# A change to a kernel

A Trainium2 kernel in raw Bass. Each change is traced through the code before it is run; then its result is given, and at the end why.

## The inputs

From the reference program:

~~~python
kernel_name = 'mk_macaron_d2_jaxref_r8_f7df9a'
~~~

The reference program's inputs, by name, type and shape:

~~~text
L0_attn_x: float32 [2, 1024, 256]
L0_attn_ln1_g: float32 [256]
L0_attn_ln1_b: float32 [256]
L0_attn_ln2_g: float32 [256]
L0_attn_ln2_b: float32 [256]
L0_attn_tm_decay: float32 [256]
L0_attn_tm_first: float32 [256]
L0_attn_tm_mk: float32 [1, 1, 256]
L0_attn_tm_mv: float32 [1, 1, 256]
L0_attn_tm_mr: float32 [1, 1, 256]
L0_attn_Wk: float32 [256, 256]
L0_attn_Wv: float32 [256, 256]
L0_attn_Wr: float32 [256, 256]
L0_attn_Wo: float32 [256, 256]
L0_attn_cm_mk: float32 [1, 1, 256]
L0_attn_cm_mr: float32 [1, 1, 256]
L0_attn_Wkey: float32 [1024, 256]
L0_attn_Wval: float32 [256, 1024]
L0_attn_Wcr: float32 [256, 256]
L0_ffn_gate_w: float32 [256, 8]
L0_ffn_w_gate: float32 [8, 256, 176]
L0_ffn_w_up: float32 [8, 256, 176]
L0_ffn_w_down: float32 [8, 176, 256]
L0_ffn_sw_gate: float32 [256, 352]
L0_ffn_sw_up: float32 [256, 352]
L0_ffn_sw_down: float32 [352, 256]
L1_attn_W_in: float32 [768, 256]
L1_attn_b_in: float32 [768]
L1_attn_W_out: float32 [256, 256]
L1_attn_b_out: float32 [256]
L1_ffn_gate_w: float32 [256, 32]
L1_ffn_wg: float32 [32, 256, 96]
L1_ffn_wu: float32 [32, 256, 96]
L1_ffn_wd: float32 [32, 96, 256]
L1_ffn_sg: float32 [256, 192]
L1_ffn_su: float32 [256, 192]
L1_ffn_sd: float32 [192, 256]
~~~

## The kernel

This version passes the check below. Parts that the changes do not touch are left out, as marked.

~~~python
import math
from contextlib import ExitStack
import concourse.bass as bass
from concourse import mybir
F32 = mybir.dt.float32
F32R = mybir.dt.float32r
I32 = mybir.dt.int32
ACT = mybir.ActivationFunctionType
ALU = mybir.AluOpType
AX = mybir.AxisListType
P = 128
D = 256
KD = D // P
BATCH, SEQ = 2, 1024
NTOK = BATCH * SEQ
BT = 512
NB = NTOK // BT
NT = BT // P
TT = NTOK // P
ST = SEQ // P
# ... lines 21 to 25 left out
LAG = 2
# ... lines 27 to 39 left out
LY = [Layer(8, 2, 176, 2), Layer(32, 6, 96, 1)]
# ... lines 41 to 43 left out
SH0, SH1 = 3, 2
# ... lines 45 to 47 left out
HID = 8
SQW = KD * D
VEC = ["ln1_g", "ln1_b", "ln2_g", "ln2_b", "tm_first", "tm_mk", "tm_mv", "tm_mr", "cm_mk", "cm_mr"]
VCOL = {n: KD * i for i, n in enumerate(VEC)}
# ... lines 52 to 61 left out
def chunk_table():
    table, runs, group, prods = [], {}, [0], [0]
    def add(key, kind, f, b, n, banks):
        first = len(table)
        for c in range(n):
            if kind != "c":
                prods[0] += 1
            table.append(Chunk(len(table), kind, f, b, c, n, banks[c % len(banks)], group[0], prods[0]))
        runs[key] = (table[first:], group[0])
# ... lines 71 to 82 stand in the diff
            add(("s", f, b), "s1", f, b, SH1, (2,) if f == 2 else (2, 6))
    return table, runs
# ... lines 85 to 94 stand in the diff
        size = 4
        for n in shape[1:]:
            size *= n
        if at is None:
            at = place[0]
            place[0] += 32 * -(-size // 32)
        return nc.alloc_sbuf_tensor_at(name, shape, dt, offset=at)
    def area(at):
        upto = [at]
        def inside(name, shape, dt):
            n = 4 * math.prod(shape[1:])
# ... lines 106 to 109 left out
    with ExitStack() as ctx:
# ... lines 111 to 126 left out
        mask = sb("mask", [P, NT, 32], F32R)
# ... lines 128 to 147 left out
        XT = sb("XT", [P, TT, D], F32)
        xnt = sb("xnt", [P, TT, D], F32)
        w_at = place[0]
        W0S = sb("W0S", [P, SH0 * 2 * CW0], F32R)
        WSQ = sb("WSQ", [P, 5 * SQW], F32)
        WH = sb("WH", [P, HID * 2 * SQW], F32R)
# ... lines 154 to 178 left out
        XA = inside("XA", [P, 2, NT, D], F32)
# ... lines 180 to 235 left out
        ps = ctx.enter_context(nc.psum_tensor("ps", [P, 8, BT], F32))
        YB, A_BANK, B_BANK = 0, 4, 6
# ... lines 238 to 243 left out
        def up_bank(f, q):
            return A_BANK if twofold(f, q) and q % 2 else TGU
        def down_bank(f, q):
            if f < 2:
                return TY
            return A_BANK + 1 if twofold(f, q) and q % 2 else 3
        S_of = {"s0": S0, "c": S0, "s1": S1}
        HL_of = {"s0": HL0, "c": HL0, "s1": HL1}
        def halves(ch):
            if ch.kind == "s0":
# ... lines 254 to 269 left out
        def tiles_of(b):
            return slice(b * NT, (b + 1) * NT)
        consts_in, consts_ready, raw_in = sem("consts_in"), sem("consts_ready"), sem("raw_in")
        x_landed = [sem(f"x_landed{b}") for b in range(NB)]
        raw_landed = [sem(f"raw_landed{i}") for i in range(SH0)]
# ... lines 275 to 280 left out
        g_used, out_sent, dv = sem("g_used"), sem("out_sent"), sem("dv")
        class NormSems:
            def __init__(self, name):
                self.var, self.inv, self.scale = sem(name + "_var"), sem(name + "_inv"), sem(name + "_scale")
                self.rows, self.turned = sem(name + "_rows"), sem(name + "_turned")
                self.hi, self.lo = sem(name + "_hi"), sem(name + "_lo")
        F_NORM = [NormSems(f"nf{f}") for f in range(4)]
        T1_NORM, T2_NORM, AT_NORM = NormSems("nt1"), NormSems("nt2"), NormSems("nat")
        class RouteSems:
            def __init__(self):
                self.logits = sem("rt_logits")
                self.zed = sem("rt_zed")
                self.score = sem("rt_score")
                self.mask = sem("rt_mask")
                self.ranked = sem("rt_ranked")
                self.slots = sem("rt_slots")
# ... lines 297 to 300 left out
        class ChunkSems:
            def __init__(self):
                self.gu = sem("ck_gu")
                self.silu = sem("ck_silu")
                self.prod = sem("ck_prod")
# ... lines 306 to 308 left out
                self.sum = sem("ck_sum")
        class TileSems:
            def __init__(self):
# ... lines 312 to 314 left out
                self.silu = sem("tl_silu")
# ... lines 316 to 369 left out
        RT, CK, TL, A0, A1 = RouteSems(), ChunkSems(), TileSems(), Mix0Sems(), AttnSems()
# ... lines 371 to 382 left out
        def _(sp):
# ... lines 384 to 386 left out
            for b in range(NB):
                sp.dma_start(XT[:, tiles_of(b), :], x_blocks[b]).then_inc(x_landed[b], 16)
# ... lines 389 to 395 left out
            rows, left = NTOK, LY[0].ROWS
            while left:
                n = min(rows, left)
# ... lines 399 to 430 left out
            sp.wait_ge(CK.gu, RUN["c", 3][0][-1].i + 1)
            sp.wait_ge(CK.gu, RUN["s", 1, 1][0][-1].i + 1)
            sp.wait_ge(F_NORM[1].lo, 2)
            sp.wait_ge(RT.logits, 4 + 2)
            sp.dma_start(W0E[:], w0e).then_inc(w0e_in, 16)
            sp.wait_ge(CK.sum, GROUP["c", 3] + 1)
            def next_weights(i):
                if i == 1:
                    sp.wait_ge(CK.sum, GROUP["s", 1, 3] + 1)
                    sp.wait_ge(RT.logits, 4 + 4)
# ... lines 441 to 448 left out
            def attention_weights(i):
                if i == 3:
                    sp.wait_ge(CK.sum, GROUP["s", 2, 3] + 1)
# ... lines 452 to 454 left out
            sp.wait_ge(CK.sum, GROUP["s", 3, 3] + 1)
            tiles(3)
            for t in range(TT):
                sp.wait_ge(g_used, GATHER0[3] + (t + 1) * LY[1].K)
                sp.dma_start(out[t * P:(t + 1) * P], XT[:, t, :]).then_inc(out_sent, 16)
            sp.wait_ge(out_sent, 16 * TT)
        @block.gpsimd
        def _(pool):
# ... lines 463 to 473 left out
            def inverse(norm, b):
                pool.wait_ge(norm.var, b + 1)
                power(rs[:, 1, tiles_of(b)], rs[:, 0, tiles_of(b)], NT).then_inc(norm.inv, 1)
# ... lines 477 to 480 left out
            def scatter_tile(f, t):
# ... lines 482 to 485 left out
                if t % NT == 0:
                    pool.wait_ge(RT.slots, NB * f + b + 1)
                    pool.wait_ge(F_NORM[f].rows, NT * (b + 1))
                for k in range(ly.K):
                    nc.gpsimd.indirect_dma_start(xd[f // 2][:, :], bass.IndirectOffsetOnAxis(ap=slot_of[:, t, k:k + 1], axis=0),
                                                 xnt[:, t, :], None).then_inc(scattered[f], 16)
            def scatter(f, b):
                for t in range(b * NT, (b + 1) * NT):
                    scatter_tile(f, t)
# ... lines 495 to 504 left out
            inverse(F_NORM[0], 0)
            inverse(F_NORM[0], 1)
            shared_weights(0)
            inverse(F_NORM[0], 2)
            shared_weights(1)
            inverse(F_NORM[0], 3)
            shared_weights(2)
            for b in range(NB):
                scatter(0, b)
            pool.wait_ge(wa_in, 16 * HID)
# ... lines 515 to 523 left out
            for s in range(STAGES):
                b1, b2, n, r = s, s - 1, s - 3, s - 4
                if 0 <= b2 < NB:
                    inverse(T2_NORM, b2)
# ... lines 528 to 532 left out
                if 0 <= n < NB:
                    inverse(F_NORM[1], n)
                if 0 <= b2 < NB:
                    pool.wait_ge(A0.aff2, b2 + 1)
                    if b1 < NB:
                        pool.wait_ge(A0.mv, b1 + 1)
                    else:
                        pool.wait_ge(A0.crm, b2)
                    difference(b2, 1, A0.dl2)
                    pool.wait_ge(T2_NORM.rows, NT * (b2 + 1))
                    pool.wait_ge(A0.xa, b2 + 1)
                    nc.gpsimd.tensor_tensor(XT[:, tiles_of(b2), :], XT[:, tiles_of(b2), :], XA[:, b2 % 2], ALU.add).then_inc(A0.xx, 1)
                if b1 + 1 < NB:
# ... lines 546 to 551 stand in the diff
                    inverse(F_NORM[2], t // NT)
            scatter_tile(2, 0)
            gather(1, 10)
            scatter_tile(2, 1)
            gather(1, 11)
            gather(1, 12)
            scatter_tile(2, 2)
            for t in range(13, TT):
                gather(1, t)
            for t in range(3, TT):
                scatter_tile(2, t)
            for t in range(TT):
                gather(2, t)
                if t in (5, 9, 13):
                    inverse(AT_NORM, (t - 5) // 4)
            for b in range(NB):
                scatter(3, b)
# ... lines 569 to 571 left out
        def _(pe):
            mm = nc.tensor.matmul
            def turn(norm, b, src, bank):
                pe.wait_ge(norm.rows, NT * (b + 1))
                for k in range(KD):
                    for a in range(NT):
                        last = nc.tensor.transpose(ps[:, bank + k, a * P:(a + 1) * P], src[:, b * NT + a, k * P:(k + 1) * P], ident[:, :])
                last.then_inc(norm.turned, 1)
            def logits(f, b, bank):
                ly = LAYER[f]
                pe.wait_ge(F_NORM[f].lo, b + 1)
                for a in range(NT):
                    terms = [(x, g, k) for x, g in ((0, 0), (0, 1), (1, 0)) for k in range(KD)]
                    for i, (x, g, k) in enumerate(terms):
                        last = mm(ps[:, bank, a * ly.E:(a + 1) * ly.E], XH[f, b][:, x, k, a * P:(a + 1) * P], gsplit[f // 2][:, g, k, :],
                                  start=(i == 0), stop=(i == len(terms) - 1))
                last.then_inc(RT.logits, 1)
            def rank(f, b, bank):
                E = LAYER[f].E
                pe.wait_ge(RT.mask, NB * f + b + 1)
                now, nxt = prefix[b % 2], prefix[(b + 1) % 2]
                ranks = ps[:, bank, 0:NT * E].rearrange("p (t e) -> p t e", t=NT)
                mm(ranks, tri[:, :], mask[:, :, 0:E], start=True, stop=False)
                mm(ranks, ones, now[:, :, 0:E], start=False, stop=True)
                half = lambda n: half_page[:, :].broadcast_to([P, n])
                upto = ps[:, bank, NT * E:(2 * NT - 1) * E].rearrange("p (t e) -> p t e", t=NT - 1)
                mm(upto, ones, now[:, 1:NT, 0:E], start=True, stop=False)
                mm(ps[:, bank, NT * E:(2 * NT - 1) * E], ones, half((NT - 1) * E), start=False, stop=True)
                mm(ps[:, bank, (2 * NT - 1) * E:2 * NT * E], ones, nxt[:, 0, 0:E], start=True, stop=False)
                mm(ps[:, bank, (2 * NT - 1) * E:2 * NT * E], ones, half(E), start=False, stop=True).then_inc(RT.ranked, 1)
# ... lines 602 to 604 left out
            def gate_up(ch, ahead):
# ... lines 606 to 610 left out
                else:
                    if ch.first:
                        pe.wait_ge(w_ready, SPLIT0 if ch.kind == "s0" else SPLIT2)
                    pe.wait_ge(F_NORM[ch.f].lo, ch.b + 1)
                    x = XH[ch.f, ch.b]
                for old in ahead:
                    if old.kind == "c":
                        pe.wait_ge(CK.silu, old.i + 1)
                    else:
                        pe.wait_ge(CK.prod, old.prods)
                gate, up, _ = halves(ch)
                for u, w in enumerate((gate, up)):
# ... lines 623 to 625 left out
                    for i, (l, r) in enumerate(terms):
                        last = mm(ps[0:ch.H, ch.bank + u, :], l, r, start=(i == 0), stop=(i == len(terms) - 1))
                last.then_inc(CK.gu, 1)
            def down(ch):
                if ch.first:
                    pe.wait_ge(CK.sum, ch.group)
                    for h in range(2):
                        mm(ps[:, YB + h, :], one[64:P, 0:1].broadcast_to([64, P]), tri[64:P, 0:64].unsqueeze(1).broadcast_to([64, 8, 64]), start=True, stop=False)
                pe.wait_ge(CK.lo, ch.i + 1)
                w = halves(ch)[2]
                for a in range(NT):
                    for i, (ph, pw) in enumerate(((0, 0), (0, 1), (1, 0))):
                        last = mm(ps[:, YB + a // 2, (a % 2) * D:(a % 2 + 1) * D], HL_of[ch.kind][0:ch.H, ph, ch.i % 2, a * P:(a + 1) * P], w[pw],
                                  start=False, stop=(ch.last and i == 2 and a % 2 == 1))
                last.then_inc(CK.down, 1)
# ... lines 641 to 646 left out
            def shared(f, b):
                chunks = RUN["s", f, b][0]
                for i, ch in enumerate(chunks):
# ... lines 650 to 738 left out
            def first_prepare():
                chunks = [ch for b in range(NB) for ch in RUN["s", 0, b][0]]
                def turned(b):
                    if b:
                        pe.wait_ge(F_NORM[0].hi, b)
                    turn(F_NORM[0], b, xnt, B_BANK)
                def first_logits(b):
                    pe.wait_ge(F_NORM[0].hi, b + 1)
                    if b:
                        pe.wait_ge(RT.zed, b)
                    E = LY[0].E
                    x = XP[b]
                    for a in range(NT):
                        for k in range(KD):
                            last = mm(ps[:, A_BANK, a * E:(a + 1) * E], x[:, k, a * P:(a + 1) * P], graw[0][:, k, :], start=(k == 0), stop=(k == KD - 1))
                    last.then_inc(RT.logits, 1)
                def ranked(b):
                    if b:
                        pe.wait_ge(RT.slots, b)
                    rank(0, b, A_BANK + 1)
                def chunk(k):
                    if k == SH0:
                        pe.wait_ge(RT.zed, NB)
                        pe.wait_ge(RT.slots, NB)
# ... lines 763 to 779 left out
                for k in range(2, len(chunks)):
                    chunk(k)
                    if k == 5:
                        expert_row(0, B_BANK)
                for ch in chunks[-2:]:
                    down(ch)
            def route_turn(b):
                if b:
                    pe.wait_ge(RT.score, NB * 2 + b)
                turn(F_NORM[2], b, xnt, TURN2)
            def route_logits(b):
# ... lines 791 to 795 left out
                last.then_inc(RT.logits, 1)
            def route_rank(b):
                if b:
                    pe.wait_ge(RT.slots, NB * 2 + b)
                rank(2, b, ROUTE)
# ... lines 801 to 808 left out
            def prepare2():
# ... lines 810 to 819 left out
                pe.wait_ge(RT.slots, NB * 2 + NB)
                expert_row(2, A_BANK)
            def project(b, i, src, done, ready):
                pe.wait_ge(ready, b + 1)
                for m in range(KD):
                    for k in range(KD):
                        last = mm(ps[:, A_BANK + m, :], square(i, k, m * P, P), src[:, k, :], start=(k == 0), stop=(k == KD - 1))
# ... lines 827 to 834 left out
            def mixing():
                stream = []
                def step(ch):
                    gate_up(ch, taken_over(ch))
                    stream.append(ch)
                def lagging(lag):
                    while len(stream) > lag:
                        down(stream.pop(0))
                for s in range(STAGES):
                    b1, b2, n, r = s, s - 1, s - 3, s - 4
                    chunks = stage_chunks(s)
                    t1, t2, nn, rr = b1 < NB, 0 <= b2 < NB, 0 <= n < NB, 0 <= r < NB
                    for j in range(max(8, len(chunks))):
                        if j < len(chunks):
                            step(chunks[j])
                        if j == 0 and t1:
# ... lines 851 to 853 left out
                                pe.wait_ge(A0.xa, b1)
                            turn(T1_NORM, b1, xnt, A_BANK)
                        if j == 1 and t2:
                            if b2 > 0:
                                pe.wait_ge(A0.sr, b2)
                            turn(T2_NORM, b2, xnt, B_BANK)
                        if j == 3 and t1:
                            pe.wait_ge(A0.aff1, b1 + 1)
                            project(b1, WK, M[0], A0.pk, A0.mk)
# ... lines 863 to 870 stand in the diff
                            pe.wait_ge(A0.kw, b1 + 1)
                            project(b1, WR, M[1], A0.pr, A0.mr)
                        if j == 5 and nn:
                            if rr:
                                pe.wait_ge(RT.slots, NB + r + 1)
                            if t2:
                                pe.wait_ge(A0.aff2, b2 + 1)
                            pe.wait_ge(A0.sr, min(b2, NB))
                            turn(F_NORM[1], n, xnt, B_BANK)
                        if j == 5 and t1:
                            pe.wait_ge(A0.sg, b1 + 1)
                            project(b1, WV, M[0], A0.pv, A0.mv)
                        if j == 6 and nn:
                            logits(1, n, B_BANK)
                        if j == 6 and t1:
                            to_rows(b1, WO, M[1], A0.po, A0.wm, A_BANK)
                        if j == 7 and t2:
                            if nn:
                                pe.wait_ge(RT.zed, NB + n + 1)
                            else:
# ... lines 891 to 897 stand in the diff
                    g = 2 * s + j
                    bank = n % 4
                    if n >= 4:
                        A1.used(pe, s, n - 4)
                    elif s:
                        pe.wait_ge(A1.add, n + 1)
                    else:
                        pe.wait_ge((TL.xT, TL.hid, TL.hT, TL.y)[n], PAIR0[3])
                    if name == "ss":
                        pe.wait_ge(A1.squares, g + 1)
# ... lines 908 to 910 left out
                    elif name == "rn":
# ... lines 912 to 933 left out
            def logits_of(b):
                pe.wait_ge(F_NORM[3].hi, b + 1)
                E = LY[1].E
                if b:
                    pe.wait_ge(RT.score, NB * 3 + b)
                for a in range(NT):
                    for k in range(KD):
                        last = mm(ps[:, A_BANK + 1, a * E:(a + 1) * E], X32[:, k, a * P:(a + 1) * P], graw[1][:, k, :], start=(k == 0), stop=(k == KD - 1))
                last.then_inc(RT.logits, 1)
            def next_turn(b):
                if b:
                    pe.wait_ge(F_NORM[3].lo, b)
                turn(F_NORM[3], b, xnt, B_BANK)
            def next_rank(b):
                if b:
                    pe.wait_ge(RT.slots, NB * 3 + b)
                rank(3, b, A_BANK)
            def first_turns(i):
                if i == 44:
                    turn(AT_NORM, 0, xnt, B_BANK)
                if i == 55:
                    pe.wait_ge(AT_NORM.hi, 1)
                    turn(AT_NORM, 1, xnt, B_BANK)
            def window():
# ... lines 958 to 960 left out
                turn(AT_NORM, 2, xnt, B_BANK)
# ... lines 962 to 973 left out
                turn(AT_NORM, 3, xnt, B_BANK)
# ... lines 975 to 986 left out
                pe.wait_ge(RT.slots, NB * 3 + NB)
                expert_row(3, A_BANK)
# ... lines 989 to 991 left out
            pe.wait_ge(CK.sum, GROUP["s", 0, 3] + 1)
# ... lines 993 to 995 left out
            pe.wait_ge(RT.slots, NB + NB)
            expert_row(1, A_BANK)
            pe.wait_ge(CK.sum, GROUP["s", 1, 3] + 1)
# ... lines 999 to 1001 left out
            pe.wait_ge(CK.sum, GROUP["s", 2, 3] + 1)
            tiles(2, first_turns)
            window()
            pe.wait_ge(CK.sum, GROUP["s", 3, 3] + 1)
            tiles(3)
        @block.scalar
        def _(act):
# ... lines 1009 to 1012 left out
            def rows(norm, b, src):
                act.wait_ge(norm.scale, b + 1)
                for a in range(NT):
                    t = b * NT + a
                    fn(xnt[:, t, :], src[:, a, :], ACT.Identity, bias=rs[:, 2, t:t + 1], scale=rs[:, 1, t:t + 1]).then_inc(norm.rows, 1)
            def high(f, b, bank):
                act.wait_ge(F_NORM[f].turned, b + 1)
                fn(XH[f, b][:, 0], ps[:, bank:bank + 2, :], ACT.Copy).then_inc(F_NORM[f].hi, 1)
            def score(f, b, bank):
                E = LAYER[f].E
                if f < 2:
                    act.wait_ge(RT.zed, NB * f + b + 1)
                    fn(sc[:, tiles_of(b), 0:E], sc[:, tiles_of(b), 0:E], ACT.Exp).then_inc(RT.score, 1)
                else:
                    act.wait_ge(RT.logits, NB * f + b + 1)
                    fn(sc[:, tiles_of(b), 0:E], ps[:, bank, 0:NT * E].rearrange("p (t e) -> p t e", t=NT), ACT.Sigmoid).then_inc(RT.score, 1)
            def silu(ch):
                act.wait_ge(CK.gu, ch.i + 1)
                if ch.i >= 2:
                    act.wait_ge(CK.lo, ch.i - 1)
                fn(S_of[ch.kind][0:ch.H, ch.i % 2, :], ps[0:ch.H, ch.bank, :], ACT.Silu).then_inc(CK.silu, 1)
            def hidden(ch):
                if ch.kind == "c":
                    act.wait_ge(CK.silu, ch.i + 1)
                else:
                    act.wait_ge(CK.prod, ch.prods)
                if ch.i >= 2:
                    act.wait_ge(CK.down, ch.i - 1)
                fn(HL_of[ch.kind][0:ch.H, 0, ch.i % 2, :], S_of[ch.kind][0:ch.H, ch.i % 2, :], ACT.Copy).then_inc(CK.hi, 1)
            def shared(f, b):
                chunks = RUN["s", f, b][0]
                for i, ch in enumerate(chunks):
                    silu(ch)
                    if i:
                        hidden(chunks[i - 1])
                hidden(chunks[-1])
            def first_prepare():
                chunks = [ch for b in range(NB) for ch in RUN["s", 0, b][0]]
                def normed(b):
                    rows(F_NORM[0], b, XT[:, tiles_of(b), :])
                def plain(b):
                    act.wait_ge(F_NORM[0].turned, b + 1)
                    fn(XP[b][:, :, :], ps[:, B_BANK:B_BANK + 2, :], ACT.Copy).then_inc(F_NORM[0].hi, 1)
# ... lines 1056 to 1058 left out
                def chunk(k):
                    silu(chunks[k])
                    if k:
                        hidden(chunks[k - 1])
# ... lines 1063 to 1066 left out
                score(0, 0, A_BANK)
                plain(1)
                normed(3)
                score(0, 1, A_BANK)
                plain(2)
                split_high(0)
                score(0, 2, A_BANK)
                plain(3)
                split_high(1)
                score(0, 3, A_BANK)
# ... lines 1077 to 1082 left out
                hidden(chunks[-1])
            def routed_rows(b):
                rows(F_NORM[2], b, XT[:, tiles_of(b), :])
# ... lines 1086 to 1088 left out
            def route_split(b):
                act.wait_ge(F_NORM[2].hi, b + 1)
                if b >= 2:
                    act.wait_ge(CK.gu, RUN["s", 2, b - 2][0][-1].i + 1)
# ... lines 1093 to 1096 left out
            def route_beside(i):
                if i in (12, 16):
                    routed_rows(i // 4 - 3)
                if i in (13, 17):
                    score(2, i // 4 - 3, TURN2)
            def prepare2():
# ... lines 1103 to 1105 left out
                score(2, 2, TURN2)
# ... lines 1107 to 1115 left out
                score(2, 3, TURN2)
# ... lines 1117 to 1121 left out
            def tiles(f, beside=None, between=None):
# ... lines 1123 to 1137 left out
                def gate(q):
# ... lines 1139 to 1147 left out
                    fn(hid[:, q % 2, 0:m, 0:ly.H], src, ACT.Silu).then_inc(TL.silu, 1)
# ... lines 1149 to 1165 left out
            def lead_rows(b):
# ... lines 1167 to 1169 left out
                for a in range(NT):
                    t = b * NT + a
                    fn(XA[:, b % 2, a, :], XT[:, t, :], ACT.Identity, bias=lead[:, 4, a:a + 1], scale=lead[:, 2, a:a + 1])
                    fn(xnt[:, t, :], XT[:, t, :], ACT.Identity, bias=lead[:, 5, a:a + 1], scale=lead[:, 3, a:a + 1]).then_inc(T1_NORM.rows, 1)
# ... lines 1174 to 1185 left out
            def mixing():
                stream = []
                sent_upto(act, PAIR0[1])
                lead_rows(0)
                for s in range(STAGES):
                    b1, b2, n, r = s, s - 1, s - 3, s - 4
                    chunks = stage_chunks(s)
                    t1, t2, nn, rr = b1 < NB, 0 <= b2 < NB, 0 <= n < NB, 0 <= r < NB
                    for j in range(max(8, len(chunks))):
                        if j < len(chunks):
                            silu(chunks[j])
                        if stream:
                            hidden(stream.pop(0))
                        if j < len(chunks):
                            stream.append(chunks[j])
                        if j == 0 and 0 <= b2 - 1 < NB:
                            act.wait_ge(A0.psr, b2)
                            if b2 - 1 >= 2:
                                act.wait_ge(CK.sum, GROUP["c", b2 - 3] + 1)
                            fn(SR[:, (b2 - 1) % 2].rearrange("p a d -> p (a d)"), ps[:, B_BANK:B_BANK + 2, :].rearrange("p a n -> p (a n)"),
                               ACT.Tanh, scale=0.5).then_inc(A0.sr, 1)
                        if j == 0 and rr:
                            score(1, r, B_BANK)
                        if j == 0 and t2:
                            rows(T2_NORM, b2, XA[:, b2 % 2])
                        if j == 1 and t1:
                            affine(T1_NORM, b1, 0, "ln1_g", "ln1_b", A_BANK, A0.mv, A0.aff1)
                        if j == 2 and t2:
                            affine(T2_NORM, b2, 1, "ln2_g", "ln2_b", B_BANK, A0.crm, A0.aff2)
                        if j == 3 and t1:
# ... lines 1216 to 1218 left out
                            for k in range(KD):
                                last = fn(KW[:, k, :], ps[:, A_BANK + k, :], ACT.Identity, bias=col("tm_first", k))
                            last.then_inc(A0.kw, 1)
                        if j == 3 and nn:
                            rows(F_NORM[1], n, XT[:, tiles_of(n), :])
                        if j == 4 and t1:
                            act.wait_ge(A0.pr, b1 + 1)
                            fn(SG[:, :, :], ps[:, A_BANK:A_BANK + 2, :], ACT.Tanh, scale=0.5).then_inc(A0.sg, 1)
                            act.wait_ge(A0.narg, b1 + 1)
                            fn(KW[:, :, :], Tm[:, :, :], ACT.Exp, scale=-1.0)
                            fn(Tm[:, :, :], Tm[:, :, :], ACT.Exp).then_inc(A0.ex, 1)
                        if j == 5 and t2:
                            act.wait_ge(A0.ckm, b2 + 1)
                            if b2 >= 2:
                                act.wait_ge(CK.gu, RUN["c", b2 - 2][0][-1].i + 1)
                            fn(OPC[b2 % 2][:, 0], M[2][:, :, :], ACT.Copy).then_inc(T2_NORM.hi, 1)
                        if j == 5 and nn:
# ... lines 1236 to 1241 stand in the diff
                act.wait_ge(AT_NORM.turned, b + 1)
                if b >= 2:
                    A1.ready(act, b - 2, "v2")
                fn(XF[:, b % 2], ps[:, bank:bank + 2, :], ACT.Copy).then_inc(AT_NORM.hi, 1)
            def first_turns(i):
                if i == 40:
                    rows(AT_NORM, 0, XT[:, tiles_of(0), :])
                if i == 46:
                    flipped(0, B_BANK)
                if i == 52:
                    rows(AT_NORM, 1, XT[:, tiles_of(1), :])
                if i == 57:
                    flipped(1, B_BANK)
# ... lines 1255 to 1272 left out
            def plain(b):
                act.wait_ge(F_NORM[3].turned, b + 1)
                if b:
                    act.wait_ge(RT.logits, NB * 3 + b)
                fn(X32[:, :, :], ps[:, B_BANK:B_BANK + 2, :], ACT.Copy).then_inc(F_NORM[3].hi, 1)
            def split_high(b):
                fn(XH[3, b][:, 0], ps[:, B_BANK:B_BANK + 2, :], ACT.Copy).then_inc(RT.zed, 1)
            def route_rows(b):
                std(F_NORM[3], b)
                rows(F_NORM[3], b, XT[:, tiles_of(b), :])
            def window():
                rows(AT_NORM, 2, XT[:, tiles_of(2), :])
                keys(0)
                keys(1)
                flipped(2, B_BANK)
                std(AT_NORM, 3)
                std(F_NORM[3], 0)
                rows(F_NORM[3], 0, XT[:, tiles_of(0), :])
# ... lines 1291 to 1293 left out
                score(3, 0, A_BANK + 1)
                rows(F_NORM[3], 1, XT[:, tiles_of(1), :])
                plain(1)
                split_high(1)
                rows(AT_NORM, 3, XT[:, tiles_of(3), :])
                keys(2)
                score(3, 1, A_BANK + 1)
                flipped(3, B_BANK)
                keys(3)
                std(F_NORM[3], 2)
                rows(F_NORM[3], 2, XT[:, tiles_of(2), :])
# ... lines 1305 to 1307 left out
                rows(F_NORM[3], 3, XT[:, tiles_of(3), :])
                score(3, 2, A_BANK + 1)
                plain(3)
                split_high(3)
                score(3, 3, A_BANK + 1)
# ... lines 1313 to 1324 left out
        def _(dve):
# ... lines 1326 to 1344 left out
            def stats(norm, b, src):
                moments(b, src)
                ts(rs[:, 0, tiles_of(b)], mv[:, tiles_of(b), 1], EPS, None, ALU.add).then_inc(norm.var, 1)
            def offsets(norm, b, root=False):
                dve.wait_ge(norm.inv, b + 1)
                if root:
                    st.do(nc.vector.reciprocal(rs[:, 1, tiles_of(b)], rs[:, 3, tiles_of(b)]))
                    st.sync()
                stt(rs[:, 2, tiles_of(b)], mv[:, tiles_of(b), 0], -1.0, rs[:, 1, tiles_of(b)], ALU.mult, ALU.mult).then_inc(norm.scale, 1)
            def lead_stats(b):
                if b:
                    dve.wait_ge(T1_NORM.rows, NT * b)
                moments(b, XT[:, tiles_of(b), :])
# ... lines 1358 to 1370 left out
            def low(f, b, bank):
                dve.wait_ge(F_NORM[f].hi, b + 1)
                tt(XH[f, b][:, 1], ps[:, bank:bank + 2, :], XH[f, b][:, 0].bitcast(F32), ALU.subtract).then_inc(F_NORM[f].lo, 1)
            def zed(f, b, bank):
                E = LAYER[f].E
                logit = ps[:, bank, 0:NT * E].rearrange("p (t e) -> p t e", t=NT)
                dve.wait_ge(RT.logits, NB * f + b + 1)
                st.do(nc.vector.tensor_reduce(smax[:, :], logit, AX.X, ALU.max))
                st.sync()
                tt(sc[:, tiles_of(b), 0:E], logit, smax[:, :].unsqueeze(2).broadcast_to([P, NT, E]), ALU.subtract).then_inc(RT.zed, 1)
            def chosen(f, b):
                ly = LAYER[f]
                E, K, W8 = ly.E, ly.K, ly.E + 8
                t0 = b * NT
                dve.wait_ge(RT.score, NB * f + b + 1)
                nc.vector.memset(idle[:, 0:1], 0.0)
                for a in range(NT):
                    last = nc.vector.max(t8[:, a, :], sc[:, t0 + a, 0:W8])
                st.do(last)
                st.sync()
                if f < 2:
                    st.do(nc.vector.tensor_reduce(tot[:, 0, tiles_of(b)], sc[:, tiles_of(b), 0:E], AX.X, ALU.add))
                else:
                    st.do(nc.vector.tensor_reduce(tot[:, 0, tiles_of(b)], t8[:, :, 0:K], AX.X, ALU.add))
                    st.sync()
                    st.do(ts(tot[:, 0, tiles_of(b)], tot[:, 0, tiles_of(b)], 1e-20, None, ALU.add))
                st.do(nc.vector.memset(t8[:, :, K:8], -1.0))
                st.sync()
                st.do(nc.vector.reciprocal(tot[:, 1, tiles_of(b)], tot[:, 0, tiles_of(b)]))
                nc.vector.memset(idle[:, 0:1], 0.0)
                for a in range(NT):
                    last = nc.vector.match_replace(rest[:, a, 0:W8], t8[:, a, :], sc[:, t0 + a, 0:W8], -2.0)
                st.do(last)
                st.sync()
                if b or f:
                    dve.wait_ge(RT.ranked, NB * f + b)
                now, nxt, couple = prefix[b % 2], prefix[(b + 1) % 2], pick[:, 0:2, :]
                f32 = lambda v: v.bitcast(F32)
                if b == 0:
                    st.do(nc.vector.memset(f32(now[:, 0, 0:E]), 0.0))
                st.do(ts(mask[:, :, 0:E], rest[:, :, 0:E], -2.0, None, ALU.is_equal))
                st.sync()
                st.do(tt(now[:, 1, 0:E], f32(now[:, 0, 0:E]), f32(mask[:, 0, 0:E]), ALU.add))
                st.do(tt(couple[:, :, 0:E], f32(mask[:, 0:NT:2, 0:E]), f32(mask[:, 1:NT:2, 0:E]), ALU.add))
                st.sync()
                st.do(tt(now[:, 2, 0:E], f32(now[:, 0, 0:E]), couple[:, 0, 0:E], ALU.add))
                st.do(tt(couple[:, 1, 0:E], couple[:, 0, 0:E], couple[:, 1, 0:E], ALU.add))
                st.sync()
                tt(now[:, 3, 0:E], f32(now[:, 2, 0:E]), f32(mask[:, 2, 0:E]), ALU.add)
                tt(nxt[:, 0, 0:E], f32(now[:, 0, 0:E]), couple[:, 1, 0:E], ALU.add).then_inc(RT.mask, 1)
            def slots(f, b, bank):
# ... lines 1422 to 1431 left out
                rank, total = ps[:, bank, 0:n], ps[:, bank, n:2 * n]
# ... lines 1433 to 1472 left out
                ts(slot_of[:, tiles_of(b), :], v8[:, tiles_of(b), :], -1.0, BIG, ALU.mult, ALU.add).then_inc(RT.slots, 1)
# ... lines 1474 to 1514 left out
            def prod(ch):
                if ch.kind == "c":
                    return
                dve.wait_ge(CK.silu, ch.i + 1)
                rows = S_of[ch.kind][0:ch.H, ch.i % 2, :]
                tt(rows, rows, ps[0:ch.H, ch.bank + 1, :], ALU.mult).then_inc(CK.prod, 1)
            def low_hidden(ch):
                dve.wait_ge(CK.hi, ch.i + 1)
                hl = HL_of[ch.kind]
                tt(hl[0:ch.H, 1, ch.i % 2, :], S_of[ch.kind][0:ch.H, ch.i % 2, :], hl[0:ch.H, 0, ch.i % 2, :].bitcast(F32), ALU.subtract).then_inc(CK.lo, 1)
            def finish(ch):
                rows = XT[:, tiles_of(ch.b), :].rearrange("p a d -> p (a d)")
                sums = ps[:, YB:YB + 2, :].rearrange("p a n -> p (a n)")
                dve.wait_ge(CK.down, ch.i + 1)
                if ch.kind == "c":
# ... lines 1530 to 1534 left out
                    stt(rows, gate, 0.5, rows, ALU.mult, ALU.add).then_inc(CK.sum, 1)
                else:
                    stt(rows, sums, 0.5, rows, ALU.mult, ALU.add).then_inc(CK.sum, 1)
# ... lines 1538 to 1545 left out
            def gathered(f, m):
                t, k, n = gather_of(f, m)
                if m % LAYER[f].NG == 0:
                    dve.wait_ge(RT.wt, NB * f + t // NT + 1)
                    dve.wait_ge(CK.sum, GROUP["s", f, t // NT] + 1)
# ... lines 1551 to 1553 left out
                stt(XT[:, t, :], G[:, n % G_RING, :], wt[:, t, k:k + 1], XT[:, t, :], ALU.mult, ALU.add).then_inc(g_used, 1)
# ... lines 1555 to 1557 left out
            def tiles(f, per_pair, after, beside=None, ahead=None, between=None):
# ... lines 1559 to 1562 left out
                def gated(q):
                    dve.wait_ge(TL.silu, q + 1)
# ... lines 1565 to 1571 left out
                def rows(q):
                    dve.wait_ge(TL.down, q + 1)
                    if q >= Y_RING:
                        dve.wait_ge(TL.sent[q % Y_RING], 16 * (q // Y_RING))
                    m = ly.tiles_in(q - q0)
                    copy(yo[:, q % Y_RING, 0:m].rearrange("p a d -> p (a d)"), ps[:, down_bank(f, q), 0:m * D]).then_inc(TL.y, 1)
# ... lines 1578 to 1601 left out
            def first_prepare():
                chunks = [ch for b in range(NB) for ch in RUN["s", 0, b][0]]
                def first_stats(b):
                    dve.wait_ge(x_landed[b], 16)
                    stats(F_NORM[0], b, XT[:, tiles_of(b), :])
                def split_low(b):
                    dve.wait_ge(x_split, b + 1)
                    dve.wait_ge(RT.logits, b + 1)
                    tt(XH[0, b][:, 1], XP[b][:, :, :], XH[0, b][:, 0].bitcast(F32), ALU.subtract).then_inc(F_NORM[0].lo, 1)
                def chunk(k):
                    prod(chunks[k])
                    if k:
                        low_hidden(chunks[k - 1])
# ... lines 1615 to 1617 left out
                offsets(F_NORM[0], 0)
                first_stats(1)
                offsets(F_NORM[0], 1)
                first_stats(2)
                zed(0, 0, A_BANK)
                offsets(F_NORM[0], 2)
                chosen(0, 0)
                first_stats(3)
                zed(0, 1, A_BANK)
                slots(0, 0, A_BANK + 1)
                offsets(F_NORM[0], 3)
                chosen(0, 1)
                zed(0, 2, A_BANK)
                slots(0, 1, A_BANK + 1)
                split_low(0)
                chosen(0, 2)
                zed(0, 3, A_BANK)
                slots(0, 2, A_BANK + 1)
                chunk(0)
                chosen(0, 3)
                split_low(1)
                chunk(1)
                slots(0, 3, A_BANK + 1)
                for k in range(2, len(chunks)):
# ... lines 1642 to 1644 left out
                    if k == 6:
                        split_low(3)
                        experts(0, B_BANK)
                low_hidden(chunks[-1])
# ... lines 1649 to 1651 left out
            def route_stats(b):
                dve.wait_ge(g_used, GATHER0[1] + (b + 1) * LY[0].NG)
                stats(F_NORM[2], b, XT[:, tiles_of(b), :])
            def route_slots(b):
                slots(2, b, ROUTE)
# ... lines 1657 to 1659 left out
            def route_ahead(i):
                if i in (12, 16):
                    offsets(F_NORM[2], i // 4 - 3)
            def route_between(i):
                if i in (13, 17):
                    chosen(2, i // 4 - 3)
# ... lines 1666 to 1670 left out
            def prepare2(first):
# ... lines 1672 to 1674 left out
                offsets(F_NORM[2], 2, True)
                gathered_all(1, first + 2, first + 4)
                chosen(2, 2)
# ... lines 1678 to 1688 left out
                offsets(F_NORM[2], 3, True)
                chosen(2, 3)
# ... lines 1691 to 1696 left out
                experts(2, A_BANK)
# ... lines 1698 to 1701 left out
            def mixing():
                stream, summed = [], []
                def finished(lag):
                    while len(summed) > lag:
                        ch = summed.pop(0)
                        if ch.last:
                            finish(ch)
# ... lines 1709 to 1711 left out
                for s in range(STAGES):
                    b1, b2, n, r = s, s - 1, s - 3, s - 4
                    chunks = stage_chunks(s)
                    t1, t2, nn, rr = b1 < NB, 0 <= b2 < NB, 0 <= n < NB, 0 <= r < NB
                    for j in range(max(8, len(chunks))):
                        if j < len(chunks):
                            prod(chunks[j])
                            stream.append(chunks[j])
                            summed.append(chunks[j])
                        if len(stream) > 1 or (stream and j >= len(chunks)):
                            low_hidden(stream.pop(0))
                        if j == 0 and t2:
                            stats(T2_NORM, b2, XA[:, b2 % 2])
                            offsets(T2_NORM, b2)
                        if j == 1 and rr:
                            chosen(1, r)
# ... lines 1728 to 1735 left out
                        if j == 2 and nn:
                            dve.wait_ge(CK.sum, GROUP["c", n] + 1)
                            stats(F_NORM[1], n, XT[:, tiles_of(n), :])
                            offsets(F_NORM[1], n)
# ... lines 1740 to 1744 left out
                        if j == 4 and rr:
                            slots(1, r, B_BANK + 1)
# ... lines 1747 to 1751 left out
                        if j == 5 and t1:
                            dve.wait_ge(A0.pv, b1 + 1)
                            dve.wait_ge(A0.ex, b1 + 1)
                            st.do(tt(KW[:, :, :], KW[:, :, :], ps[:, A_BANK:A_BANK + 2, :], ALU.mult))
# ... lines 1756 to 1760 left out
                        if j == 5 and nn:
                            low(1, n, B_BANK)
# ... lines 1763 to 1767 left out
                        if j == 6 and b1 + 1 < NB:
                            lead_stats(b1 + 1)
                        if j == 6 and nn:
                            zed(1, n, B_BANK)
                        if j == 7 and t1:
                            rows = XA[:, b1 % 2].rearrange("p a d -> p (a d)")
                            dve.wait_ge(A0.po, b1 + 1)
                            stt(rows, ps[:, A_BANK:A_BANK + 2, :].rearrange("p a n -> p (a n)"), 0.5, rows, ALU.mult, ALU.add).then_inc(A0.xa, 1)
                            dve.wait_ge(A0.xa, b1 + 1)
# ... lines 1777 to 1786 stand in the diff
                st.do(tt(XT[:, tiles_of(b), :], XT[:, tiles_of(b), :], xnt[:, tiles_of(b), :], ALU.add))
                st.sync()
                st.do(tt(XT[:, tiles_of(b), :], XT[:, tiles_of(b), :], BROW[:, :].unsqueeze(1).broadcast_to([P, NT, D]), ALU.add))
            def rotated(g, name, dst, done):
                bank = lambda n: (len(SETS) * (g % 2) + SETS.index(n)) % 4
                when = slice((g % 2) * BT, (g % 2 + 1) * BT)
                for part, table, tmp in ((name, COS, TA), (name + "p", SIN, TB)):
                    A1.ready(dve, g, part)
                    stt(tmp[:, :], ps[:, bank(part), :], BCOL[:, WCOL[part]:WCOL[part] + 1], table[:, when], ALU.add, ALU.mult).then_inc(A1.taken, 1)
# ... lines 1796 to 1798 left out
            def key_sums(g):
# ... lines 1800 to 1808 left out
                for k, name in enumerate(("v1", "v2")):
# ... lines 1810 to 1820 left out
            def added(s, h):
                rows = XT[:, s * ST + 2 * h:s * ST + 2 * h + 2, :].rearrange("p t d -> p (t d)")
                dve.wait_ge(A1.y, 4 * s + h + 1)
                tt(rows, rows, ps[:, h, :], ALU.add).then_inc(A1.add, 1)
            def split_low(b):
                dve.wait_ge(RT.zed, NB * 2 + b + 1)
                tt(XH[3, b][:, 1], ps[:, B_BANK:B_BANK + 2, :], XH[3, b][:, 0].bitcast(F32), ALU.subtract).then_inc(F_NORM[3].lo, 1)
            def normed(b):
                stats(AT_NORM, b, XT[:, tiles_of(b), :])
                offsets(AT_NORM, b, b >= 2)
            def first_turns(i):
                NG = LY[1].NG
                if i in (35, 47, 59):
                    b = (i - 35) // 12
                    dve.wait_ge(g_used, GATHER0[2] + (b + 1) * NG)
                    stats(AT_NORM, b, XT[:, tiles_of(b), :])
                if i in (39, 51, 63):
                    offsets(AT_NORM, (i - 39) // 12)
# ... lines 1839 to 1843 left out
            def window(first):
# ... lines 1845 to 1862 left out
                stats(AT_NORM, 3, XT[:, tiles_of(3), :])
                offsets(AT_NORM, 3, True)
# ... lines 1865 to 1867 left out
                stats(F_NORM[f], 0, XT[:, tiles_of(0), :])
                offsets(F_NORM[f], 0, True)
# ... lines 1870 to 1872 left out
                stats(F_NORM[f], 1, XT[:, tiles_of(1), :])
                offsets(F_NORM[f], 1, True)
                rotated(2, "k1", KB[:, 0, 0, :], A1.krot)
                split_low(0)
                chosen(f, 0)
                rotated(2, "q1", QT[:, 0, 0, :], A1.qrot)
                slots(f, 0, A_BANK)
                split_low(1)
                key_sums(2)
                chosen(f, 1)
                residual(2)
                slots(f, 1, A_BANK)
# ... lines 1885 to 1889 left out
                for h in range(ST // 2):
                    added(1, h)
                    if h % 2:
                        b = 2 + h // 2
                        dve.wait_ge(A1.add, 5 + h)
                        stats(F_NORM[f], b, XT[:, tiles_of(b), :])
                offsets(F_NORM[f], 2, True)
                offsets(F_NORM[f], 3, True)
                for b in (2, 3):
                    split_low(b)
                    chosen(f, b)
                    slots(f, b, A_BANK)
                for b in range(NB):
                    shared(f, b)
                experts(f, A_BANK)
# ... lines 1905 to 1942 left out
def expert_table(gate, up, down, ly):
    import numpy as np
    E, H = ly.E, ly.H
# ... lines 1946 to 1999 left out
~~~

## The check

Each version is built for the chip and then run in the instruction-level simulator with its race detector on. The run must end, and the outputs must be finite and agree with the reference within bounds. A version can fail by a data race, a semaphore race, a deadlock, NaN or inf, wrong values, a read of memory that it has not written, or a refusal by the build. The simulator fills memory that was never written with NaN and refuses most reads of bytes that still belong to an earlier tile.

## Change 1, to the kernel above

~~~diff
--- before.py
+++ after.py
@@ -71,12 +71,9 @@
         group[0] += 1
     for b, banks in enumerate(((2, 2, 2), (4, 2, 4), (2, 4, 2), (4, 2, 4))):
         add(("s", 0, b), "s0", 0, b, SH0, banks)
-    add(("c", 0), "c", None, 0, HID, (2, 3))
-    add(("c", 1), "c", None, 1, HID, (2, 3))
-    add(("c", 2), "c", None, 2, HID, (2, 3))
-    add(("s", 1, 0), "s0", 1, 0, SH0, (2,))
-    add(("c", 3), "c", None, 3, HID, (2, 3))
-    for b in range(1, NB):
+    for b in range(NB):
+        add(("c", b), "c", None, b, HID, (2, 3))
+    for b in range(NB):
         add(("s", 1, b), "s0", 1, b, SH0, (2,))
     for f in (2, 3):
         for b in range(NB):
@@ -85,10 +82,9 @@
 CH, RUN = chunk_table()
 GROUP = {key: g for key, (_, g) in RUN.items()}
 def stage_chunks(s):
-    run = lambda *key: RUN[key][0] if key in RUN else []
-    return (run("c", s - 2) if s >= 2 else []) + (run("s", 1, s - 4) if s >= 4 else [])
-STAGES = 8
-STREAM = [ch for s in range(STAGES) for ch in stage_chunks(s)]
+    return RUN["c", s - 2][0] if 2 <= s < 2 + NB else []
+STAGES = 2 + NB
+DRAIN = [ch for b in range(NB) for ch in RUN["s", 1, b][0]]
 def program(nc, x_in, w0s, w0e, wsq, wa0, w1, wsh1, win, wout, gate0, gate1, vecs, rope, bcol, brow, ident_in, tri_in, cvec_in, xd, yd, out):
     place = [32 * -(-nc.sbuf_base // 32)]
     def sb(name, shape, dt, at=None):
@@ -546,6 +542,9 @@
                     inverse_lead(b1 + 1)
                 if 0 <= r < NB:
                     scatter(1, r)
+            inverse(F_NORM[1], NB - 1)
+            for b in range(STAGES - 4, NB):
+                scatter(1, b)
             for t in range(10):
                 gather(1, t)
                 if t in (3, 7):
@@ -863,8 +862,6 @@
                         if j == 3 and rr:
                             if t2:
                                 pe.wait_ge(A0.aff2, b2 + 1)
-                            elif r == NB - 1:
-                                pe.wait_ge(RT.mask, NB + NB)
                             pe.wait_ge(A0.sr, min(b2, NB))
                             rank(1, r, B_BANK + 1)
                         if j == 4 and t1:
@@ -891,7 +888,17 @@
                                 pe.wait_ge(A0.aff2, b2 + 1)
                             to_rows(b2, WCR, M[2], A0.psr, A0.crm, B_BANK)
                         lagging(LAG)
-                    lagging(LAG if s + 1 < STAGES and stage_chunks(s + 1) else 0)
+                for d, ch in enumerate(DRAIN):
+                    step(ch)
+                    if d == 2:
+                        turn(F_NORM[1], NB - 1, xnt, A_BANK)
+                        rank(1, NB - 2, B_BANK + 1)
+                    if d == 3:
+                        logits(1, NB - 1, A_BANK)
+                    if d == 5:
+                        rank(1, NB - 1, A_BANK + 1)
+                    lagging(1)
+                lagging(0)
             def attend(s, n0, n1):
                 for n in range(n0, n1):
                     j, name = n // len(SETS), SETS[n % len(SETS)]
@@ -1236,6 +1243,18 @@
                             high(1, n, B_BANK)
                         if j == 7 and b1 + 1 < NB:
                             lead_rows(b1 + 1)
+                for d, ch in enumerate(DRAIN):
+                    silu(ch)
+                    hidden(stream.pop(0))
+                    stream.append(ch)
+                    if d == 0:
+                        score(1, NB - 2, B_BANK)
+                    if d == 1:
+                        rows(F_NORM[1], NB - 1, XT[:, tiles_of(NB - 1), :])
+                    if d == 2:
+                        high(1, NB - 1, A_BANK)
+                    if d == 4:
+                        score(1, NB - 1, A_BANK)
                 for ch in stream:
                     hidden(ch)
             def flipped(b, bank):
@@ -1777,10 +1796,30 @@
                         if j == 7 and b1 + 1 < NB:
                             lead_offsets(b1 + 1)
                         finished(LAG)
-                    if s + 1 == STAGES or not stage_chunks(s + 1):
-                        for ch in stream:
-                            low_hidden(ch)
-                        finished(0)
+                for d, ch in enumerate(DRAIN):
+                    prod(ch)
+                    stream.append(ch)
+                    summed.append(ch)
+                    low_hidden(stream.pop(0))
+                    finished(1)
+                    if d == 0:
+                        dve.wait_ge(CK.sum, GROUP["c", NB - 1] + 1)
+                        stats(F_NORM[1], NB - 1, XT[:, tiles_of(NB - 1), :])
+                        offsets(F_NORM[1], NB - 1)
+                    if d == 1:
+                        chosen(1, NB - 2)
+                    if d == 2:
+                        low(1, NB - 1, A_BANK)
+                    if d == 3:
+                        slots(1, NB - 2, B_BANK + 1)
+                        zed(1, NB - 1, A_BANK)
+                    if d == 4:
+                        chosen(1, NB - 1)
+                    if d == 6:
+                        slots(1, NB - 1, A_BANK + 1)
+                for ch in stream:
+                    low_hidden(ch)
+                finished(0)
                 experts(1, A_BANK)
             def residual(b):
                 dve.wait_ge(AT_NORM.rows, NT * (b + 1))
~~~

### Trace

1. Hunks in order.
 - Chunk table: the order becomes c0 to c3, then ("s",1,0) to ("s",1,3). Indices, groups and `prods` change.
 - `STAGES` goes from 8 to 6, `stage_chunks` gives only c chunks, `STREAM` goes and `DRAIN` holds 12 shared chunks.
 - Pool: after the loop, `inverse(F_NORM[1], 3)` and scatter(1, 2) and (1, 3).
 - PE: a `RT.mask` wait is removed. The end-of-stage `lagging` is replaced by a drain loop with turn and logits on A_BANK (4, 5) and ranks on banks 7 and 5.
 - ACT: a drain loop with silu, hidden, score, rows and high.
 - DVE: a drain loop with prod, low_hidden, finish, stats, chosen, low, slots and zed.

2. Numbering. The first phase has 12 chunks (0 to 11). c0 to c3 are 12 to 43, and shared layer 1 is 44 to 55 in threes. CK counters are compared with `ch.i`, so every engine must run in index order. Stages 2 to 5 run 12 to 43 and DRAIN runs 44 to 55, which matches. `prods` skips kind "c", as `prod` does: chunk 44 has prods 13, the thirteenth increment. Groups: c0 to c3 are 4 to 7 and s1 is 8 to 11, in the order of the `finish` calls.

3. State at the end of s=5.
 - PE `lagging(LAG)` leaves [42, 43].
 - ACT leaves [43] in its stream.
 - DVE pops when `len(stream) > 1`, leaving [43], and `finished(LAG)` leaves [42, 43] in summed.
 - With eight chunks per stage, c2's last chunk (35) finishes at s=5, j=1. The `j == 2 and nn` wait on `GROUP["c", n]` follows it.

4. Trip d=0: does it cycle?
 - PE `step(44)` needs banks 2 and 3, released by silu of 42 and 43 at s=5. The body of `taken_over` is left out. `F_NORM[1].lo` 1 is long met.
 - ACT `silu(44)` waits CK.lo 43, which low_hidden(42) gave at j=7. `hidden(43)` waits CK.down 42, and 41 was put down at j=7.
 - DVE `prod(44)`, then `low_hidden(43)` gives CK.lo 44.
 - PE `lagging(1)` then runs down(42) and down(43). DVE `finished(1)` pops both and `finish(43)` meets CK.down 44. No engine waits on its own later work.
 - ACT `score(1, 2)` needs RT.zed 7, given by zed(1,2) at s=5, j=6.

5. Statistics of block 3. After `finish(43)`, DVE waits `GROUP["c", 3] + 1` = 8 and runs stats. Pool must reach `inverse(F_NORM[1], 3)`. Its last loop work is scatter(1,1), which needs RT.slots 6 (DVE, s=5, j=4) and rows 8. It then takes var 4 and gives inv 4, and `offsets` continues. The late scatters wait for slots 7 and 8 and come after this inverse, so Pool does not block DVE.

6. Trip d=1. PE down(44) is first and waits CK.sum 8, given by finish(43). DVE `low_hidden(44)` needs CK.hi 45, from ACT `hidden(44)`, which follows `silu(45)` and needs prod(44) and CK.down 43. All are met. ACT then runs rows of block 3 on scale 4. DVE `chosen(1, 2)` needs RT.score 7 and RT.ranked 6; rank(1,1) ran at s=5, j=3.

7. Banks 4 and 5 at d=2. `turn(F_NORM[1], NB - 1, xnt, A_BANK)` waits only rows 16. Could DVE still be reading the `to_rows` result there? That read, the `stt(... A_BANK ...)` with `A0.xa`, is at s=3, j=7, and DVE waits `A0.xa` right after it. The later scale increment leads to rows and so to the turn. The ACT readers of the A banks precede that result. At s=4 and 5 `t1` is false, so nothing printed in the loop uses those banks again. The chain orders it.

8. The xnt block 3. ACT writes it at d=1. PE's turn of T2_NORM 3 at s=4 read it, and its `turned` count fed affine, c3 and finish(43), upstream of scale. Ordered.

9. Bank 7 at d=2. `rank(1, NB - 2, B_BANK + 1)` waits RT.mask 7. The bank held the turn of block 2, read by ACT high and DVE low(1,2). `low` waits for hi and precedes chosen(1,2) on DVE, which gives the mask. logits(1,2) went to bank 6. The Trainium skill's PSUM page makes two engines on one bank and quadrant an error; here the mask separates them. The removed `pe.wait_ge(RT.mask, NB + NB)` applied only to r=3, and `rank` has its own mask wait.

10. Rest of d=2 and d=3. ACT high(1,3) waits turned 4, and DVE low waits hi 4. PE logits(1,3) on bank 4 waits lo 4, after both readers. DVE `finish(46)` at d=3 needs CK.down 47: PE's down(46) follows logits, and logits depends only on DVE d=2. Then slots(1,2) takes ranked 7, and zed(1,3) takes logits 8.

11. d=4 to d=6. ACT score(1,3) waits zed 8 (DVE d=3). DVE chosen(1,3) takes score 8 and ranked 7; the latter also guards `mask` and `prefix[0]`, which rank(1,2) read. PE rank(1,3) on bank 5 at d=5 takes mask 8, and bank 5's last reader, low(1,3), precedes it. DVE slots at d=6 takes ranked 8. down(47) waits finish(46). A middle trip, d=7 (chunk 51): silu waits lo 50 and hidden(50) waits down 49, from earlier trips.

12. Tail. PE `lagging(0)` runs down(55) on CK.lo 56. ACT's trailing `hidden` and DVE's trailing `low_hidden` supply it, and `finished(0)` completes group 11. PE then waits RT.slots 8 before `expert_row(1, A_BANK)`, after zed(1,3) read bank 4.

13. XH lifetime. Shared chunks of block 0 now read XH[1,0] after XH[1,2] is written at s=5, and those of block 1 after XH[1,3] is written at d=2. Would a ring of two break this? The allocation is left out. The W0E load waits only for gate-ups through ("s",1,1), `F_NORM[1].lo` 2 and logits 6, which points to blocks 0 and 1 apart from 2 and 3: a load gated that early could not otherwise share their space. c3's gate-ups precede the turn on PE, so late writes into an area retired by c3 are also safe.

14. W0E gate. CK.gu 50 means gate_up(49), after down(47), which needed ("s",1,0) finished. The following CK.sum wait for c3 is therefore already covered.

15. `STREAM` has no printed use besides its definition; a use in an omitted line cannot be judged.

16. Weighing. No printed line yields a cycle or an unordered access. The riskiest new access is the A_BANK turn at d=2, closed by the `F_NORM[1].rows` wait through scale and `A0.xa`. The remaining doubt lies in the unprinted XH layout and `taken_over`. The forecast is a pass.

Verdict before the run: it passes the check (chance of passing: 84 in 100).

### Result

The version passed the check. It also gave the right result on a Trainium2 chip.

## Why change 1 passed

A near version failed with a data race:

~~~text
RaceCondition: Single-core race (core 0)
READ(XT_86) without proper synchronization with prior op WRITE(XT_86) which is DVE instruction #736, but this READ is only synchronized with DVE instructions through #735.
Prior Instruction I-19516 : DVE TensorScalarPtr wait:S[dv]>=305 out=[dt.float32@XT_86_set+3072:[[4096, 128], [1, 1024]]] in=[dt.float32@SR_106_set+1024:[[2048, 128], [1, 1024]], 0.5, dt.float32@XT_86_set+3072:[[4096, 128], [1, 1024]]] op0=AluOpType.mult reverse0=False op1=AluOpType.add reverse1=False apply_transpose=False is_tensor_scalar_addr=False is_scalar_tensor_tensor=True is_tensor_tensor_scan=False negate_second_output=False  update:S[ck_sum]++1
[cut]
~~~

From that version to this one:

~~~diff
--- before.py
+++ after.py
@@ -1804,4 +1804,5 @@
                     finished(1)
                     if d == 0:
+                        dve.wait_ge(CK.sum, GROUP["c", NB - 1] + 1)
                         stats(F_NORM[1], NB - 1, XT[:, tiles_of(NB - 1), :])
                         offsets(F_NORM[1], NB - 1)
~~~

The easiest place to break is trip d=0 of the DVE drain. `finished(1)` turns summed [42, 43, 44] into `finish(43)`, which rewrites block 3 of `XT` and raises `CK.sum`. `stats(F_NORM[1], NB - 1, ...)` then reads that block on the same engine. The line between them, `dve.wait_ge(CK.sum, GROUP["c", NB - 1] + 1)`, waits for 7 + 1 = 8, the increment of that write.

The near version differs only by lacking this line. Its message names a DVE write at `XT_86_set+3072` that updates `S[ck_sum]`. The offset is 3 × 4 × 256 = 3072, block 3; `SR_106_set+1024` is half 1, block 3 % 2; the 0.5 and the add match `stt(rows, gate, 0.5, rows, ...)`. The read is not shown; it is likely the one inside `stats`, whose `moments` body is left out.

The rule comes from the message (synchronized only through #735, the write being #736). The Trainium skill's VectorE page agrees: the pipeline drain does not make a same-engine read-after-write safe without a semaphore. The near version on a chip: not run.

The other new accesses are chained by counts: the `A_BANK` turn by rows 16, rank of block 2 by mask 7.

The trace in hindsight. The forecast was right. Step 5 quotes the deciding wait, "waits `GROUP["c", 3] + 1` = 8", but tests it only for a cycle with Pool; it never says the wait also orders DVE's own write of block 3 before its own read. Step 16 ranks the `A_BANK` turn as riskiest, and the near version shows the `CK.sum` line to be load-bearing.

Recounted: chunks 12 to 43 and 44 to 55, groups 4 to 7 and 8 to 11, prods 13, ranked 6 and 7, mask 7 and 8, gu 50. 

Step 13 rests on left-out `XH` layout and infers it from the `W0E` gate; step 15 and the `taken_over` remark also rest on left-out lines. The pass settles these doubts for the simulator, and the chip run gave the right result.

To carry over. When a drain loop moves a statistics read directly behind the update of the same rows on VectorE, check for a semaphore wait on that update's own increment, with the group count recomputed for the new order; queue order alone does not cover it.
